# A change to a kernel

A Trainium2 kernel in raw Bass for eight cores. Each change is traced through the code before it is run; then its result is given, and at the end why.

## The inputs

From the reference program:

~~~python
kernel_name = 'mk_adj_resnorm_d1_adj_r2_6a1ece'
_drawn_inputs = setup_inputs
def setup_inputs(seed: int=0):
    np.random.seed(seed)
    _w = jnp.asarray
    def _rec_inputs():
        import jax
        import jax.numpy as jnp
        _gk = jax.random.key(seed)
        x = -9.806e-05 + 1 * jax.random.normal(jax.random.fold_in(_gk, 1), (8192, 128), jnp.float32)
        _a = jax.random.bernoulli(jax.random.fold_in(_gk, 2), 0.00195312, (8192, 8192))
        _a = jnp.logical_or(_a, jnp.eye(8192, dtype=bool))
        _af = _a.astype(jnp.float32)
        adj = _af
        return (x, adj)
    x, adj = _rec_inputs()
    def _L0_gnn_setup():
        import jax, jax.numpy as jnp
        import numpy as np
        N, F_IN, HEADS, F_OUT = (2048, 128, 4, 32)
        DENSITY = 0.05
        key = jax.random.key(seed)
        k_x, k_adj, k_w, k_as, k_ad, k_b = jax.random.split(key, 6)
        x = jax.random.normal(k_x, (N, F_IN), dtype=jnp.float32)
        adj = (jax.random.uniform(k_adj, (N, N)) < DENSITY).astype(jnp.float32)
        adj = jnp.maximum(adj, jnp.eye(N, dtype=jnp.float32))
        weight = jax.random.normal(k_w, (HEADS * F_OUT, F_IN), dtype=jnp.float32) * 0.1
        att_src = jax.random.normal(k_as, (1, HEADS, F_OUT), dtype=jnp.float32) * 0.1
        att_dst = jax.random.normal(k_ad, (1, HEADS, F_OUT), dtype=jnp.float32) * 0.1
        bias = jax.random.normal(k_b, (HEADS * F_OUT,), dtype=jnp.float32) * 0.1
        return {'x': x, 'adj_matrix': adj, 'weight': weight, 'att_src': att_src, 'att_dst': att_dst, 'bias': bias}
    _L0_gnn_all = _L0_gnn_setup()
    _L0_gnn_in = {k: v for k, v in _L0_gnn_all.items() if k in ('weight', 'att_src', 'att_dst', 'bias')}
    del _L0_gnn_all
    return {'x': x, 'adj': adj, 'L0_gnn_weight': _L0_gnn_in['weight'], 'L0_gnn_att_src': _L0_gnn_in['att_src'], 'L0_gnn_att_dst': _L0_gnn_in['att_dst'], 'L0_gnn_bias': _L0_gnn_in['bias']}
def setup_inputs(seed=0):
    import zlib
    import numpy as np
    out = dict(_drawn_inputs(seed))
    spreads = {}
    factors = {}
    for name, (base, spread) in spreads.items():
        noise = np.random.default_rng([zlib.crc32(name.encode()), seed]).standard_normal(out[name].shape)
        drawn = base * np.exp(spread * noise) if base else spread * noise
        out[name] = jnp.asarray(drawn.astype(out[name].dtype))
    for name, factor in factors.items():
        out[name] = (out[name] * factor).astype(out[name].dtype)
    return out
~~~

## The kernel

This version passes the check below. Parts that the changes do not touch are left out, as marked.

~~~python
import numpy as np
import concourse.bass as bass
from concourse import mybir
from contextlib import ExitStack
F32 = mybir.dt.float32
F16 = mybir.dt.float16
F8 = mybir.dt.float8e4
I32 = mybir.dt.int32
ALU = mybir.AluOpType
ACT = mybir.ActivationFunctionType
AX = mybir.AxisListType
CORES = 8
P = 128
UT = 2
def gat_residual_layernorm(nc, xT, x_own, adj, weights, att_cols, bias, out):
    FEAT, N = xT.shape
    OWN = x_own.shape[0]
    HEADS = 4
    PASSES = 2
    HP = HEADS // PASSES
    FO = FEAT // HEADS
    TILES = N // P
    BLKS = OWN // P
    UNITS = TILES // UT
    TOTAL = PASSES * UNITS
    VW = FO + 1
    PW = 2 * VW
    HALF = HP * PW
    RW = HP * VW
    SETS = HP + 1
    ROW = HEADS * VW
    BANK = 512
    MAXIMA = HEADS + 2
    HBANK = 4
    HBANKS = 4
    HSTEP = BANK // 2
    NMASK = 9
    EDGE = [1, 3]
    CH = 4
    CHUNKS = TILES // CH
    PART_TILES = [4, 4] + [8] * (TILES // 8 - 1) + [8] * (TILES // 8) * (PASSES - 1)
    PARTS = len(PART_TILES)
    PART_START = [sum(PART_TILES[:n]) for n in range(PARTS + 1)]
    PART_UNIT = [t // UT for t in PART_START]
    PART_OF = [max(n for n in range(PARTS) if PART_UNIT[n] <= k) for k in range(PASSES * (TILES // UT))]
    WIDE = max(PART_TILES)
    FIRST = PART_TILES[0]
    QC = FIRST * HP
    QU = UT * HP
    NF = 2
    NV = 3
    CAST_FROM = 10
    XLOADS = [512, 512, 1024, 1024, 1024, 1024, 1024, 1024, 512, 512]
    X_AHEAD = 3
    S_EARLY = 14
    DCOLS = ROW + HEADS
    SIGN_SHIFT = 3
    FLAG = 2.0 ** -5
    TOP = 2.0 ** 15
    EPS = 1e-5
    PAIRS = [(j, h) for h in range(HP) for j in range(UT)]
    DBC_AFTER = [1, 2]
    PIECE = BANK
    NEGATED_EARLY = 2
    EARLY_COMPARES = ((4, 0, 0), (5, 0, 1), (6, 1, 0), (7, 1, 1), (8, 2, 0), (9, 2, 1), (10, 3, 0), (11, 3, 1))
    EARLY_SIGNS = ((4, 0), (6, 0), (7, 1), (9, 1), (10, 2), (12, 2), (13, 3), (15, 3))
    FIRST_PACK = 13
    EARLY_UNITS = 4
    LEAD = 2
    ADJ_FIRST = 2
    X_BEFORE_ADJ = 6
    RES_BEHIND = 4
    ADJ_HALF = UNITS // 2
    WEIGHTS_AT = 10
    BIAS_AT = 26
    SUMS_AT = 1
    EARLY_SIGNED = 4
    FIRST_ENDS = 8
    ENDS_AT = 4
    WARM = 28
    WA_WARM = 8
    KEEP_WARM = 12
    GROUPS = [(0, 2), (2, 3), (5, 3)]
    SCALAR_NORMS = 2
    def vector_pairs(k):
        if k < UNITS:
            return PAIRS[:1] if k > 4 and k % 2 else PAIRS[:2]
        if k < UNITS + 5 or k >= TOTAL - 3:
            return PAIRS[:2]
        return PAIRS[:1] if k < UNITS + 14 or k % 2 else PAIRS[:2]
    def scalar_pairs(k):
        return [p for p in PAIRS if p not in vector_pairs(k)]
    ctx = ExitStack()
    with ctx:
        def sb(name, shape, dt):
            return ctx.enter_context(nc.sbuf_tensor(name, shape, dt))
        def sem(name):
            return ctx.enter_context(nc.semaphore(name))
# ... lines 99 to 101 left out
        def adj_unit(u):
            return adj_low[:, u, :, :] if u < ADJ_HALF else adj_high[:, u - ADJ_HALF, :, :]
# ... lines 104 to 106 left out
        d_bc = sb("d_bc", [P, HEADS, OWN], F32)
# ... lines 108 to 112 left out
        x_res = sb("x_res", [P, BLKS, FEAT], F32)
# ... lines 114 to 120 left out
        bias_bc = sb("bias_bc", [P, FEAT], F32)
        SC = PASSES * TILES * HP
# ... lines 123 to 139 left out
        ones = sb("ones", [MAXIMA, P], F32)
        zeros16 = sb("zeros16", [P, P], F16)
        warm = sb("warm", [P, 2], F32)
        w_in = sb("w_in", [P, 2, FEAT], F32)
        w_rhs = sb("w_rhs", [P, DCOLS], F32)
        w_heads = w_rhs[:, 0:ROW].rearrange("p (h v) -> p h v", h=HEADS)
        head_of = sb("head_of", [P, HEADS], F32)
        att_in = sb("att_in", [P, 2], F32)
        att = sb("att", [P, 2 * HEADS], F32)
        ps = ctx.enter_context(nc.psum_tensor("ps", [P, 8, BANK], F32))
        w_loaded = sem("w_loaded")
        att_loaded = sem("att_loaded")
        bias_loaded = sem("bias_loaded")
        res_loaded = sem("res_loaded")
        x_loaded = [sem(f"x_loaded{i}") for i in range(len(XLOADS))]
# ... lines 155 to 164 left out
        dbc_ready = sem("dbc_ready")
        dbc_scalar = sem("dbc_scalar")
        dbc_vector = sem("dbc_vector")
        h_ready = sem("h_ready")
        h_copied = sem("h_copied")
        s_copied = sem("s_copied")
        negated = sem("negated")
# ... lines 172 to 198 left out
        res_biased = sem("res_biased")
# ... lines 200 to 207 left out
        LAST = slice((PASSES - 1) * HP * FO, FEAT)
        def block_sums(b):
            return ps[:, b, 0:SETS * 2 * PW].rearrange("p (k c) -> p k c", k=SETS)
        def totals(own):
            return raw[:, own, HP, 0:RW].rearrange("p b (h v) -> p b h v", h=HP)
        def masked(own, k):
            return raw[:, own, 0:HP, k * VW:(k + 1) * VW]
        def weights_of(own, i):
            return (w_m[:, i * HP:(i + 1) * HP, own].rearrange("p h b -> p b h").unsqueeze(3)
                    .to_broadcast([P, own.stop - own.start, HP, VW]))
        def factors(n, t0, t1):
            return fbuf[:, n % NF, t0 * HP:t1 * HP, :, :].rearrange("p (t h) k v -> p t (h k v)", t=t1 - t0)
        block = ctx.enter_context(nc.Block())
        @block.sync
        def _(sp):
            sp.dma_start(att_in[:, :], att_cols).then_inc(att_loaded, 16)
            for i in range(len(XLOADS)):
                sp.dma_start(x_all[:, starts[i]:starts[i + 1]], xT[:, starts[i]:starts[i + 1]]).then_inc(x_loaded[i], 16)
            sp.dma_start(bias_bc[:, :], bias.partition_broadcast(P)).then_inc(bias_loaded, 16)
            sp.wait_ge(a_loaded[RES_BEHIND], 16)
            sp.dma_start(x_res[:, :, :], x_own.rearrange("(b p) f -> p b f", p=P)).then_inc(res_loaded, 16)
            out_t = out.rearrange("(b p) f -> p b f", p=P)
            scaled = 0
            for e, (b0, nb) in enumerate(GROUPS):
                if e < SCALAR_NORMS:
                    scaled += nb
                    sp.wait_ge(y_scaled, scaled)
                else:
                    sp.wait_ge(y_ready, e - SCALAR_NORMS + 1)
                sp.dma_start(out_t[:, b0:b0 + nb, :], y[:, b0:b0 + nb, :]).then_inc(out_stored, 16)
            sp.wait_ge(out_stored, 16 * len(GROUPS))
        @block.tensor
        def _(pe):
            def zero_products(n, bank):
                for _ in range(n):
                    nc.tensor.matmul(ps[:, bank, 0:P], zeros16[:, :], zeros16[:, :], start=True, stop=True)
            pe.wait_ge(zeros_ready, 1)
            zero_products(WARM, 1)
            pe.wait_ge(w_loaded, 16)
            pe.wait_ge(att_ready, 1)
            nc.tensor.matmul(ps[:, 0, 0:2 * HEADS], w_in[:, 0, :], att[:, :], start=True, stop=True).then_inc(wa_ready, 1)
            zero_products(WA_WARM, 1)
            pe.wait_ge(wa_copied, 1)
            def spread_target(i, bank):
                h, half = divmod(i, 2)
                nc.tensor.matmul(ps[:, bank, :], w_rhs[:, ROW + h:ROW + h + 1].to_broadcast([P, P]),
                                 x_all[:, half * PIECE:(half + 1) * PIECE], start=True, stop=True).then_inc(dbc_ready, 1)
            loads = 0
            for c in range(CHUNKS):
                while starts[loads] < (c + 1) * CH * P:
                    pe.wait_ge(x_loaded[loads], 16)
                    loads += 1
                if c >= HBANKS // 2:
                    pe.wait_ge(h_copied, c - HBANKS // 2 + 1)
                cols = DCOLS if c * CH < BLKS else ROW
                for j in range(CH):
                    t = c * CH + j
                    last = nc.tensor.matmul(ps[:, HBANK + (2 * c + j // 2) % HBANKS, j % 2 * HSTEP:j % 2 * HSTEP + cols],
                                            x_all[:, t * P:(t + 1) * P], w_rhs[:, 0:cols], start=True, stop=True)
                last.then_inc(h_ready, 1)
                if c in DBC_AFTER:
                    h = DBC_AFTER.index(c)
                    spread_target(2 * h, 2 - 2 * h)
                    spread_target(2 * h + 1, 3 - 2 * h)
            pe.wait_ge(dbc_scalar, 2)
            pe.wait_ge(dbc_vector, 2)
            spread_target(4, 2)
            pe.wait_ge(mx_ready, 1)
            nc.tensor.transpose(ps[0:MAXIMA, 0, 0:P], mx[:, :], ident[:, :]).then_inc(mxT_ready, 1)
            spread_target(5, 3)
            pe.wait_ge(diag_ready, 1)
            nc.tensor.matmul(ps[:, 1, 0:MAXIMA], ones[:, :], mx_diag[:, :], start=True, stop=True).then_inc(mxa_ready, 1)
            pe.wait_ge(h_copied, CHUNKS)
            spread_target(6, 6)
            spread_target(7, 7)
            zero_products(KEEP_WARM, 0)
            def open_block(i, b):
                if i:
                    pe.wait_ge(sums_out, b + 1)
                elif b == 2:
                    pe.wait_ge(dbc_scalar, 4)
                elif b == 6:
                    pe.wait_ge(dbc_vector, 3)
                elif b == 7:
                    pe.wait_ge(dbc_scalar, 5)
                nc.tensor.matmul(ps[:, b, 0:1], zeros16[:, :], zeros16[:, 0:1], start=True, stop=False, skip_group_check=True)
            def close_block(b):
                nc.tensor.matmul(ps[:, b, 0:1], zeros16[:, :], zeros16[:, 0:1],
                                 start=False, stop=True, skip_group_check=True).then_inc(sums_done, 1)
            def await_unit(k):
                if k < PART_UNIT[1]:
                    pe.wait_ge(first_lo, k + 1)
                elif k in PART_UNIT:
                    pe.wait_ge(lo_ready, PART_OF[k])
                pe.wait_ge(masks_ready, k + 1)
            def products(k, b):
                u = k % UNITS
# ... lines 305 to 333 left out
                    close_block(b)
        @block.scalar
        def _(act):
            act.dma_start(w_in[:, :, :], weights).then_inc(w_loaded, 16)
            act.wait_ge(consts_ready, 1)
            nc.scalar.activation(warm[:, 1:2], ident[:, 0:1], ACT.Exp)
            def sign(k, j, h):
                i, u = divmod(k, UNITS)
                at = (i * TILES + u * UT + j) * HP + h
                return nc.scalar.activation(mask8[:, k % NMASK, h, j, :], d_bc[:, i * HP + h, :],
                                            ACT.Sign, bias=s_all[:, at:at + 1], saturate=False)
            def copy_target(i, bank):
                h, half = divmod(i, 2)
                act.wait_ge(dbc_ready, i + 1)
                nc.scalar.copy(d_bc[:, h, half * PIECE:(half + 1) * PIECE], ps[:, bank, :]).then_inc(dbc_scalar, 1)
            turn = 0
            for c in range(CHUNKS):
                act.wait_ge(h_ready, c + 1)
                b0 = HBANK + 2 * c % HBANKS
                tiles = ps[:, b0:b0 + 2, :].rearrange("p b (t w) -> p (b t) w", t=2)
                if c * CH < BLKS:
                    nc.scalar.copy(d_col[:, :, c * CH:(c + 1) * CH].rearrange("p h t -> p t h"), tiles[:, :, ROW:DCOLS]).then_inc(dcol_copied, 1)
                nc.scalar.copy(hp[:, :, c * CH * RW:(c + 1) * CH * RW].rearrange("p s (t w) -> p t s w", t=CH),
                               tiles[:, :, 0:ROW].rearrange("p t (s w) -> p t s w", s=PASSES)).then_inc(h_copied, 1)
                if c in DBC_AFTER:
                    copy_target(2 * DBC_AFTER.index(c), 2 - 2 * DBC_AFTER.index(c))
                for at, k in EARLY_SIGNS:
                    if at == c:
                        j, h = scalar_pairs(k)[turn % 2]
                        act.wait_ge(s_copied, 2)
                        act.wait_ge(dbc_vector, h + 1)
                        act.wait_ge(dbc_scalar, h + 1)
                        last = sign(k, j, h)
                        if turn % 2:
                            last.then_inc(signs_ready, 1)
                        turn += 1
            copy_target(4, 2)
            copy_target(5, 3)
            act.wait_ge(shifted, 1)
            nc.scalar.activation(e12[:, 0:QC, 0], s_shift[:, 0:QC], ACT.Exp).then_inc(exps_ready, 1)
            nc.scalar.activation(e12[:, 0:QC, 1], s_shift[:, 0:QC], ACT.Exp, scale=0.2).then_inc(exps_ready, 1)
            def high_parts(n):
                if n >= NV:
                    act.wait_ge(units_done, PART_UNIT[n - NV + 1])
                act.wait_ge(f_ready, n)
                tiles = PART_TILES[n]
                nc.scalar.copy(vals[:, n % NV, 0, 0:tiles, :], factors(n, 0, tiles)).then_inc(hi_ready, 1)
            def signs(k):
                if k >= NMASK:
                    act.wait_ge(units_done, k - NMASK + 1)
                for j, h in scalar_pairs(k):
                    last = sign(k, j, h)
                last.then_inc(signs_ready, 1)
            def evacuate(b):
                act.wait_ge(sums_done, b + 1)
                nc.scalar.copy(raw[:, b, :, :], block_sums(b)).then_inc(sums_out, 1)
            for u in range(FIRST // UT):
                act.wait_ge(first_f, u + 1)
                nc.scalar.copy(vals[:, 0, 0, u * UT:(u + 1) * UT, :], factors(0, u * UT, (u + 1) * UT)).then_inc(first_hi, 1)
            copy_target(7, 7)
            act.wait_ge(shifted, 2)
            nc.scalar.activation(e12[:, QC:SC, 0], s_shift[:, QC:SC], ACT.Exp).then_inc(exps_ready, 1)
            nc.scalar.activation(e12[:, QC:SC, 1], s_shift[:, QC:SC], ACT.Exp, scale=0.2).then_inc(exps_ready, 1)
            high_parts(1)
            for k in range(EARLY_SIGNED, TOTAL):
                if k == UNITS:
                    act.wait_ge(dbc_vector, 3)
                signs(k)
                if k == EARLY_SIGNED:
                    high_parts(2)
                elif k + 3 in PART_UNIT[3:CAST_FROM]:
                    high_parts(PART_OF[k + 3])
                if k == WEIGHTS_AT + 1:
                    act.wait_ge(weights_shifted, 1)
                    nc.scalar.activation(w_m[:, :, :], w_m[:, :, :], ACT.Exp, scale=0.8).then_inc(weights_ready, 1)
                if k == UNITS + SUMS_AT:
                    for b in range(BLKS):
                        evacuate(b)
            def scale_group(e):
                b0, nb = GROUPS[e]
                act.wait_ge(nmean_ready, e + 1)
                for o in range(b0, b0 + nb):
                    nc.scalar.activation(y[:, o, :], y[:, o, :], ACT.Identity, bias=nmean[:, o:o + 1],
                                         scale=rstd[:, o:o + 1]).then_inc(y_scaled, 1)
# ... lines 418 to 425 left out
        def _(dve):
            steps = [0]
            def link(ins):
                steps[0] += 1
                ins.then_inc(dve_step, 1)
                dve.wait_ge(dve_step, steps[0])
            nc.vector.memset(zeros16[:, :], 0.0).then_inc(zeros_ready, 1)
            nc.vector.memset(ones[:, :], 1.0)
            nc.vector.memset(x_top[:, len(XLOADS):len(XLOADS) + 1], 1.0)
            dve.wait_ge(consts_ready, 1)
            dve.wait_ge(att_loaded, 16)
            for k in range(2):
                last = nc.vector.tensor_scalar(att[:, k * HEADS:(k + 1) * HEADS], head_of[:, :], att_in[:, k:k + 1], None, ALU.mult)
            last.then_inc(att_ready, 1)
            dve.wait_ge(w_loaded, 16)
            nc.vector.tensor_copy(w_heads[:, :, 0:FO], w_in[:, 1, :].rearrange("f (h v) -> f h v", h=HEADS))
            dve.wait_ge(wa_ready, 1)
            nc.vector.tensor_copy(w_heads[:, :, FO], ps[:, 0, 0:HEADS])
            nc.vector.tensor_copy(w_rhs[:, ROW:DCOLS], ps[:, 0, HEADS:2 * HEADS]).then_inc(wa_copied, 1)
            link(nc.vector.tensor_reduce(w_sum[:, :], w_in[:, 0, :], axis=AX.X, op=ALU.add, apply_absolute_value=True))
            nc.vector.tensor_scalar(mx[:, HEADS + 1:MAXIMA], w_sum[:, :], 1.0, None, ALU.max)
            s_tiles = s_all[:, :].rearrange("p (s t h) -> p s t h", s=PASSES, h=HP)
            s_in_hp = hq[:, :, FO].rearrange("p (s t h) -> p s t h", s=PASSES, h=HP)
            def largest_s(t0, t1, to):
                return nc.vector.tensor_reduce(s_part[:, :, to].rearrange("p (s h) -> p s h", s=PASSES),
                                               s_in_hp[:, :, t0:t1, :].rearrange("p s t h -> p s h t"), axis=AX.X, op=ALU.max)
# ... lines 452 to 458 left out
            def pack_unit(k):
                if k < UNITS:
                    dve.wait_ge(a_loaded[k], 16)
                dve.wait_ge(compared, k + 1)
                dve.wait_ge(signs_ready, k + 1)
                flags = mask_words[:, k % NMASK, :, :]
                adj_words = adj_unit(k % UNITS).rearrange("p j m -> p (j m)").bitcast(I32)
                nc.vector.scalar_tensor_tensor(flags, flags, SIGN_SHIFT,
                                               adj_words.unsqueeze(1).to_broadcast([P, HP, UT * OWN // 4]),
                                               ALU.logical_shift_right, ALU.bitwise_and).then_inc(masks_ready, 1)
            def negate_s(t0, t1, i):
                at = slice((i * TILES + t0) * HP, (i * TILES + t1) * HP)
                return nc.vector.tensor_scalar(neg_s[:, at], s_all[:, at], -1.0, None, ALU.mult)
            loads = 0
            for c in range(CHUNKS):
                while loads < len(XLOADS) and starts[loads] < min((c + X_AHEAD) * CH * P, N):
                    dve.wait_ge(x_loaded[loads], 16)
                    nc.vector.tensor_reduce(x_top[:, loads:loads + 1], x_all[:, starts[loads]:starts[loads + 1]], axis=AX.X,
                                            op=ALU.max, apply_absolute_value=True).then_inc(reduced, 1)
                    loads += 1
                dve.wait_ge(h_copied, c + 1)
                if c == CHUNKS - 1:
                    largest_s(S_EARLY * CH, TILES, 1).then_inc(reduced, 1)
                nc.vector.tensor_copy(s_tiles[:, :, c * CH:(c + 1) * CH, :], s_in_hp[:, :, c * CH:(c + 1) * CH, :]).then_inc(s_copied, 1)
                if c in DBC_AFTER:
                    h = DBC_AFTER.index(c)
                    dve.wait_ge(dbc_ready, 2 * h + 2)
                    nc.vector.tensor_copy(d_bc[:, h, PIECE:OWN], ps[:, 3 - 2 * h, :]).then_inc(dbc_vector, 1)
                if c == S_EARLY - 1:
                    largest_s(0, S_EARLY * CH, 0).then_inc(reduced, 1)
                if c == NEGATED_EARLY:
                    dve.wait_ge(s_copied, EARLY_UNITS * UT // CH)
                    negate_s(0, EARLY_UNITS * UT, 0).then_inc(negated, 1)
                for at, k, pair in EARLY_COMPARES:
                    if at == c:
                        dve.wait_ge(negated, 1)
                        j, h = vector_pairs(k)[pair]
                        dve.wait_ge(dbc_scalar, h + 1)
                        dve.wait_ge(dbc_vector, h + 1)
                        last = compare(k, [(j, h)])
                        if pair == len(vector_pairs(k)) - 1:
# ... lines 500 to 502 left out
                if c == CHUNKS - 2:
                    dve.wait_ge(reduced, len(XLOADS) + 1)
                    nc.vector.tensor_reduce(mx[:, HEADS:HEADS + 1], x_top[:, :], axis=AX.X, op=ALU.max)
            dve.wait_ge(reduced, len(XLOADS) + 2)
            nc.vector.tensor_reduce(mx[:, 0:HEADS], s_part[:, :, :], axis=AX.X, op=ALU.max).then_inc(mx_ready, 1)
            dve.wait_ge(s_copied, CHUNKS)
            negate_s(EARLY_UNITS * UT, TILES, 0)
            negate_s(0, TILES, 1).then_inc(negated, 1)
            dve.wait_ge(mxT_ready, 1)
            dve.wait_ge(scale_ready, 1)
# ... lines 513 to 515 left out
            def shift(maxima, t0, t1, passes):
                return nc.vector.tensor_tensor(
                    s_shift[:, :].rearrange("p (s t h) -> p s t h", s=PASSES, h=HP)[:, passes, t0:t1, :], s_tiles[:, passes, t0:t1, :],
                    maxima.rearrange("p (s h) -> p s h", s=PASSES)[:, passes, :].unsqueeze(2)
                    .to_broadcast([P, passes.stop - passes.start, t1 - t0, HP]), ALU.subtract)
            shift(ps[:, 1, 0:HEADS], 0, CH, slice(0, 1)).then_inc(shifted, 1)
            link(nc.vector.tensor_copy(mxa[:, :], ps[:, 1, 0:MAXIMA]))
            link(nc.vector.tensor_tensor(bound[:, :], mxa[:, HEADS:HEADS + 1], mxa[:, HEADS + 1:MAXIMA], ALU.mult))
# ... lines 524 to 532 left out
            def first_low_parts(u):
                tiles = slice(u * UT, (u + 1) * UT)
                dve.wait_ge(first_hi, u + 1)
                nc.vector.tensor_tensor(vals[:, 0, 1, tiles, :], factors(0, u * UT, (u + 1) * UT),
                                        vals[:, 0, 0, tiles, :], ALU.subtract).then_inc(first_lo, 1)
            first_low_parts(0)
            shift(mxa[:, 0:HEADS], CH, TILES, slice(0, 1))
            shift(mxa[:, 0:HEADS], 0, TILES, slice(1, PASSES)).then_inc(shifted, 1)
            first_low_parts(1)
            dve.wait_ge(dbc_ready, 7)
            nc.vector.tensor_copy(d_bc[:, 3, 0:PIECE], ps[:, 6, :]).then_inc(dbc_vector, 1)
            def low_parts(n):
                if n < CAST_FROM:
                    dve.wait_ge(hi_ready, n)
                else:
                    dve.wait_ge(hi_cast, 16 * (n - CAST_FROM + 1))
                tiles = PART_TILES[n]
                nc.vector.tensor_tensor(vals[:, n % NV, 1, 0:tiles, :], factors(n, 0, tiles),
                                        vals[:, n % NV, 0, 0:tiles, :], ALU.subtract).then_inc(lo_ready, 1)
            def product(n):
                if n == NF:
                    dve.wait_ge(first_lo, FIRST // UT)
                elif n > NF:
                    dve.wait_ge(lo_ready, n - NF)
                q = slice(PART_START[n] * HP, PART_START[n + 1] * HP)
                shape = [P, q.stop - q.start, 2, VW]
                nc.vector.tensor_tensor(fbuf[:, n % NF, 0:shape[1], :, :], hq[:, q, :].unsqueeze(2).to_broadcast(shape),
                                        e12[:, q, :].unsqueeze(3).to_broadcast(shape), ALU.mult).then_inc(f_ready, 1)
            def compare_unit(k):
                if k >= TOTAL:
                    return
                if k >= NMASK:
                    dve.wait_ge(units_done, k - NMASK + 1)
                if k == UNITS:
                    dve.wait_ge(dbc_scalar, 5)
                    dve.wait_ge(dbc_vector, 3)
                compare(k, vector_pairs(k)).then_inc(compared, 1)
            everything = slice(0, BLKS)
            first = y[:, :, 0:HP * FO].rearrange("p b (h v) -> p b h v", h=HP)
            def end_first_pass(at):
# ... lines 573 to 592 left out
                    dve.wait_ge(first_end, 5)
                    last = nc.vector.tensor_tensor(first, total[:, :, :, 0:FO], rden[:, :, :].unsqueeze(3).to_broadcast([P, BLKS, HP, FO]), ALU.mult)
                elif at == 6:
                    dve.wait_ge(res_biased, 1)
                    dve.wait_ge(first_end, 6)
                    last = nc.vector.tensor_tensor(y[:, :, 0:HP * FO], y[:, :, 0:HP * FO], x_res[:, :, 0:HP * FO], ALU.add)
                else:
# ... lines 600 to 604 left out
            nc.vector.tensor_scalar(e12[:, QC:SC, :], e12[:, QC:SC, :], hscale[:, :], None, ALU.mult).then_inc(exps_scaled, 1)
            dve.wait_ge(exps_scaled, 1)
            product(1)
            dve.wait_ge(negated, 2)
            pack_unit(1)
            low_parts(1)
            product(2)
            for k in range(2, TOTAL):
                compare_unit(k + LEAD)
                if k == WEIGHTS_AT:
                    dve.wait_ge(dcol_copied, BLKS // CH)
                    nc.vector.tensor_tensor(w_m[:, :, :], d_col[:, :, :], mxa[:, 0:HEADS].unsqueeze(2).to_broadcast([P, HEADS, BLKS]),
                                            ALU.add).then_inc(weights_shifted, 1)
                if k == BIAS_AT:
                    dve.wait_ge(bias_loaded, 16)
                    dve.wait_ge(res_loaded, 16)
                    nc.vector.tensor_tensor(x_res[:, :, :], x_res[:, :, :], bias_bc[:, :].unsqueeze(1).to_broadcast([P, BLKS, FEAT]),
                                            ALU.add).then_inc(res_biased, 1)
                if k + 1 in PART_UNIT[2:PARTS]:
                    n = PART_OF[k + 1]
                    low_parts(n)
# ... lines 626 to 632 left out
            def step(e, ins):
                done[0] += 1
                done_of[e] = done[0]
                ins.then_inc(final_step, 1)
            def after_step(e):
                dve.wait_ge(final_step, done_of[e])
            def own_of(e):
                b0, nb = GROUPS[e]
                return slice(b0, b0 + nb)
            def add_parts(e):
                own = own_of(e)
                dve.wait_ge(low_out, own.stop)
                sums = ps[:, own, 0:SETS * 2 * PW].rearrange("p b (k c) -> p b k c", k=SETS)
                step(e, nc.vector.tensor_tensor(raw[:, own, :, 0:PW], sums[:, :, :, 0:PW], raw[:, own, :, PW:2 * PW], ALU.add))
# ... lines 647 to 653 left out
            def weigh(e):
                own = own_of(e)
                after_step(e)
                step(e, nc.vector.tensor_tensor(totals(own), totals(own), weights_of(own, PASSES - 1), ALU.mult))
            def add_masked(e):
                own = own_of(e)
                after_step(e)
                step(e, nc.vector.tensor_tensor(totals(own), totals(own), masked(own, 1), ALU.add))
            def invert(e):
                own = own_of(e)
                after_step(e)
                step(e, nc.vector.reciprocal(rden[:, own, :], totals(own)[:, :, :, FO]))
# ... lines 666 to 670 left out
            def residual(e):
                own = own_of(e)
                after_step(e)
                step(e, nc.vector.tensor_tensor(y[:, own, LAST], y[:, own, LAST], x_res[:, own, LAST], ALU.add))
# ... lines 675 to 686 left out
            def add_eps(e):
                own = own_of(e)
                after_step(e)
                nc.vector.tensor_scalar(rstd[:, own], mv[:, own, 1], EPS, None, ALU.add).then_inc(var_ready, 1)
            def negate_mean(e):
                own = own_of(e)
                dve.wait_ge(rstd_ready, e + 1)
                nc.vector.scalar_tensor_tensor(nmean[:, own], mv[:, own, 0], -1.0, rstd[:, own], ALU.mult, ALU.mult).then_inc(nmean_ready, 1)
# ... lines 695 to 713 left out
        def _(pool):
            nc.gpsimd.memset(ident[:, :], 0.0)
            nc.gpsimd.memset(head_of[:, :], 1.0).then_inc(pool_const, 1)
            pool.wait_ge(pool_const, 1)
            nc.gpsimd.affine_select(out=ident[:, :], in_=ident[:, :], compare_op=ALU.not_equal, fill=1.0, base=0,
                                    pattern=[[-1, P]], channel_multiplier=1)
            nc.gpsimd.affine_select(out=head_of[:, :], in_=head_of[:, :], compare_op=ALU.is_ge, fill=0.0, base=0,
                                    pattern=[[-FO, HEADS]], channel_multiplier=1).then_inc(pool_const, 1)
            pool.wait_ge(pool_const, 2)
            nc.gpsimd.affine_select(out=head_of[:, :], in_=head_of[:, :], compare_op=ALU.is_ge, fill=0.0, base=FO - 1,
                                    pattern=[[FO, HEADS]], channel_multiplier=-1).then_inc(consts_ready, 1)
            nc.gpsimd.tensor_copy(mx_scale[:, :], ident[0:MAXIMA, 0:MAXIMA]).then_inc(pool_const, 1)
            pool.wait_ge(pool_const, 3)
            nc.gpsimd.tensor_scalar(mx_scale[:, HEADS:HEADS + 1], mx_scale[:, HEADS:HEADS + 1], 1.0 / TOP, None, ALU.mult).then_inc(scale_ready, 1)
            nc.gpsimd.memset(halfpow[:, :], -0.5).then_inc(half_ready, 1)
            def load(u):
                pool.dma_start(adj_unit(u), adj[u]).then_inc(a_loaded[u], 16)
            pool.wait_ge(x_loaded[X_BEFORE_ADJ], 16)
            for u in range(ADJ_FIRST):
                load(u)
            pool.wait_ge(x_loaded[len(XLOADS) - 1], 16)
            for u in range(ADJ_FIRST, ADJ_HALF):
                load(u)
            pool.wait_ge(s_copied, CHUNKS)
            nc.gpsimd.memset(hq[:, :, FO], 1.0).then_inc(ones_set, 1)
            pool.wait_ge(reduced, len(XLOADS))
            pool.wait_ge(h_ready, CHUNKS)
            pool.wait_ge(dbc_ready, 2 * HEADS)
            for u in range(ADJ_HALF, UNITS):
                load(u)
            for n in range(CAST_FROM, PARTS):
                pool.wait_ge(f_ready, n)
                pool.wait_ge(units_done, PART_UNIT[n - NV + 1])
                tiles = PART_TILES[n]
                pool.dma_start(vals[:, n % NV, 0, 0:tiles, :], factors(n, 0, tiles)).then_inc(hi_cast, 16)
            pool.wait_ge(half_ready, 1)
            for e, (b0, nb) in enumerate(GROUPS):
                pool.wait_ge(var_ready, e + 1)
                nc.gpsimd.tensor_tensor(rstd[:, b0:b0 + nb], rstd[:, b0:b0 + nb], halfpow[:, b0:b0 + nb], ALU.pow).then_inc(rstd_ready, 1)
_ORDER = ["xT", "x_own", "adj", "weights", "att", "bias"]
def kernel(x, adj, L0_gnn_weight, L0_gnn_att_src, L0_gnn_att_dst, L0_gnn_bias):
    import concourse.bacc as bacc
    from concourse.bass_utils import run_bass_kernel_spmd
    x, adj, weight = np.asarray(x), np.asarray(adj), np.asarray(L0_gnn_weight)
    n, feat = x.shape
    own = n // CORES
    common = {
        "weights": np.ascontiguousarray(np.stack([weight, weight.T], axis=1)),
        "att": np.ascontiguousarray(np.stack([np.asarray(L0_gnn_att_src).reshape(feat),
                                              np.asarray(L0_gnn_att_dst).reshape(feat)], axis=1)),
        "bias": np.ascontiguousarray(np.asarray(L0_gnn_bias)),
    }
    maps = []
    for c in range(CORES):
        mine = slice(c * own, (c + 1) * own)
        order = (np.arange(n) + c * own) % n
        a = adj[order, mine].reshape(n // (UT * P), UT, P, own).transpose(0, 2, 1, 3)
        maps.append(dict(common, xT=np.ascontiguousarray(x[order].T), x_own=np.ascontiguousarray(x[mine]),
                         adj=np.ascontiguousarray(a)))
    nc = bacc.Bacc("TRN2", target_bir_lowering=False, num_devices=1)
    args = [nc.dram_tensor(f"in_{name}", maps[0][name].shape, mybir.dt.from_np(maps[0][name].dtype), kind="ExternalInput").ap()
            for name in _ORDER]
    args.append(nc.dram_tensor("out", (own, feat), F32, kind="ExternalOutput").ap())
    gat_residual_layernorm(nc, *args)
    r = run_bass_kernel_spmd(nc, [{f"in_{name}": a for name, a in m.items()} for m in maps], core_ids=list(range(CORES)))
    return np.concatenate([r.results[c]["out"] for c in range(CORES)], axis=0)
~~~

## The check

Each version is built for the chip and then run in the instruction-level simulator with its race detector on. The run must end, and the outputs must be finite and agree with the reference within bounds. A version can fail by a data race, a semaphore race, a deadlock, NaN or inf, wrong values, a read of memory that it has not written, or a refusal by the build. The simulator fills memory that was never written with NaN and refuses most reads of bytes that still belong to an earlier tile. The race detector takes semaphore waits and drains, with what follows from them, as order. Queue order serves between TensorE's matmuls and transposes, except in the row-tile case below; on another engine it does not order a compute instruction's write after an earlier compute instruction's read, whatever the distance. It also counts as data races, when nothing orders them, two engines on one PSUM bank and 32-partition quadrant, reads included; two matmuls from different row tiles of one tiling mode into one bank and quadrant; and two Pool instructions in which different Q7 cores both read or both write the same 16 partitions, the cores being counted from each operand's start partition. A wait on an engine's compute instruction covers its earlier compute instructions. Most reads of SBUF or PSUM bytes last written under another tensor's name are refused, padding included.

## Change 1, to the kernel above

~~~diff
--- before.py
+++ after.py
@@ -12,7 +12,7 @@
 CORES = 8
 P = 128
 UT = 2
-def gat_residual_layernorm(nc, xT, x_own, adj, weights, att_cols, bias, out):
+def gat_residual_layernorm(nc, xT, x_own, adj, weights, bias, out):
     FEAT, N = xT.shape
     OWN = x_own.shape[0]
     HEADS = 4
@@ -31,8 +31,7 @@
     ROW = HEADS * VW
     BANK = 512
     MAXIMA = HEADS + 2
-    HBANK = 4
-    HBANKS = 4
+    HBANKS = (4, 6, 2)
     HSTEP = BANK // 2
     NMASK = 9
     EDGE = [1, 3]
@@ -59,22 +58,23 @@
     TOP = 2.0 ** 15
     EPS = 1e-5
     PAIRS = [(j, h) for h in range(HP) for j in range(UT)]
-    DBC_AFTER = [1, 2]
+    DBC_AFTER = [-1, 1]
     PIECE = BANK
-    NEGATED_EARLY = 2
-    EARLY_COMPARES = ((4, 0, 0), (5, 0, 1), (6, 1, 0), (7, 1, 1), (8, 2, 0), (9, 2, 1), (10, 3, 0), (11, 3, 1))
-    EARLY_SIGNS = ((4, 0), (6, 0), (7, 1), (9, 1), (10, 2), (12, 2), (13, 3), (15, 3))
+    S_CHUNKS = 2
+    S_COPIES = [2, 4, 6, 14, 16]
+    NEGATED_AT = [2, 4, 6]
+    EARLY_COMPARES = ((2, 0, 0), (3, 0, 1), (4, 1, 0), (5, 1, 1), (6, 2, 0), (7, 2, 1), (8, 3, 0), (9, 3, 1))
+    EARLY_SIGNS = ((2, 0), (3, 0), (5, 1), (6, 1), (7, 2), (8, 2), (9, 3), (11, 3))
     FIRST_PACK = 13
     EARLY_UNITS = 4
     LEAD = 2
     ADJ_FIRST = 2
     X_BEFORE_ADJ = 6
-    RES_BEHIND = 4
+    RES_BEHIND = 29
     ADJ_HALF = UNITS // 2
     WEIGHTS_AT = 10
-    BIAS_AT = 26
+    BIAS_BEHIND = 11
     SUMS_AT = 1
-    EARLY_SIGNED = 4
     FIRST_ENDS = 8
     ENDS_AT = 4
     WARM = 28
@@ -84,7 +84,7 @@
     SCALAR_NORMS = 2
     def vector_pairs(k):
         if k < UNITS:
-            return PAIRS[:1] if k > 4 and k % 2 else PAIRS[:2]
+            return PAIRS[:1] if k >= EARLY_UNITS and k % 2 else PAIRS[:2]
         if k < UNITS + 5 or k >= TOTAL - 3:
             return PAIRS[:2]
         return PAIRS[:1] if k < UNITS + 14 or k % 2 else PAIRS[:2]
@@ -140,15 +140,15 @@
         ones = sb("ones", [MAXIMA, P], F32)
         zeros16 = sb("zeros16", [P, P], F16)
         warm = sb("warm", [P, 2], F32)
-        w_in = sb("w_in", [P, 2, FEAT], F32)
+        w_att = sb("w_att", [P, 2 * FEAT + 2], F32)
+        w_in = w_att[:, 0:2 * FEAT].rearrange("p (k f) -> p k f", k=2)
+        att_in = w_att[:, 2 * FEAT:2 * FEAT + 2]
         w_rhs = sb("w_rhs", [P, DCOLS], F32)
         w_heads = w_rhs[:, 0:ROW].rearrange("p (h v) -> p h v", h=HEADS)
         head_of = sb("head_of", [P, HEADS], F32)
-        att_in = sb("att_in", [P, 2], F32)
         att = sb("att", [P, 2 * HEADS], F32)
         ps = ctx.enter_context(nc.psum_tensor("ps", [P, 8, BANK], F32))
         w_loaded = sem("w_loaded")
-        att_loaded = sem("att_loaded")
         bias_loaded = sem("bias_loaded")
         res_loaded = sem("res_loaded")
         x_loaded = [sem(f"x_loaded{i}") for i in range(len(XLOADS))]
@@ -220,7 +220,6 @@
         block = ctx.enter_context(nc.Block())
         @block.sync
         def _(sp):
-            sp.dma_start(att_in[:, :], att_cols).then_inc(att_loaded, 16)
             for i in range(len(XLOADS)):
                 sp.dma_start(x_all[:, starts[i]:starts[i + 1]], xT[:, starts[i]:starts[i + 1]]).then_inc(x_loaded[i], 16)
             sp.dma_start(bias_bc[:, :], bias.partition_broadcast(P)).then_inc(bias_loaded, 16)
@@ -253,43 +252,53 @@
                 nc.tensor.matmul(ps[:, bank, :], w_rhs[:, ROW + h:ROW + h + 1].to_broadcast([P, P]),
                                  x_all[:, half * PIECE:(half + 1) * PIECE], start=True, stop=True).then_inc(dbc_ready, 1)
             loads = 0
+            while starts[loads] < 2 * PIECE:
+                pe.wait_ge(x_loaded[loads], 16)
+                spread_target(loads, 2 + loads)
+                loads += 1
             for c in range(CHUNKS):
                 while starts[loads] < (c + 1) * CH * P:
                     pe.wait_ge(x_loaded[loads], 16)
                     loads += 1
-                if c >= HBANKS // 2:
-                    pe.wait_ge(h_copied, c - HBANKS // 2 + 1)
+                if c == 2:
+                    pe.wait_ge(dbc_scalar, 1)
+                    pe.wait_ge(dbc_vector, 1)
+                if c >= len(HBANKS):
+                    pe.wait_ge(h_copied, c - len(HBANKS) + 1)
                 cols = DCOLS if c * CH < BLKS else ROW
                 for j in range(CH):
                     t = c * CH + j
-                    last = nc.tensor.matmul(ps[:, HBANK + (2 * c + j // 2) % HBANKS, j % 2 * HSTEP:j % 2 * HSTEP + cols],
+                    last = nc.tensor.matmul(ps[:, HBANKS[c % len(HBANKS)] + j // 2, j % 2 * HSTEP:j % 2 * HSTEP + cols],
                                             x_all[:, t * P:(t + 1) * P], w_rhs[:, 0:cols], start=True, stop=True)
                 last.then_inc(h_ready, 1)
                 if c in DBC_AFTER:
                     h = DBC_AFTER.index(c)
                     spread_target(2 * h, 2 - 2 * h)
                     spread_target(2 * h + 1, 3 - 2 * h)
+            pe.wait_ge(h_copied, CHUNKS - 2)
+            spread_target(4, 6)
             pe.wait_ge(dbc_scalar, 2)
             pe.wait_ge(dbc_vector, 2)
-            spread_target(4, 2)
             pe.wait_ge(mx_ready, 1)
             nc.tensor.transpose(ps[0:MAXIMA, 0, 0:P], mx[:, :], ident[:, :]).then_inc(mxT_ready, 1)
-            spread_target(5, 3)
+            spread_target(5, 7)
             pe.wait_ge(diag_ready, 1)
             nc.tensor.matmul(ps[:, 1, 0:MAXIMA], ones[:, :], mx_diag[:, :], start=True, stop=True).then_inc(mxa_ready, 1)
-            pe.wait_ge(h_copied, CHUNKS)
-            spread_target(6, 6)
-            spread_target(7, 7)
+            pe.wait_ge(h_copied, CHUNKS - 1)
+            spread_target(6, 2)
+            spread_target(7, 3)
             zero_products(KEEP_WARM, 0)
             def open_block(i, b):
                 if i:
                     pe.wait_ge(sums_out, b + 1)
                 elif b == 2:
+                    pe.wait_ge(dbc_vector, 3)
+                elif b == 3:
+                    pe.wait_ge(dbc_scalar, 5)
+                elif b == 4:
+                    pe.wait_ge(h_copied, CHUNKS)
+                elif b == 6:
                     pe.wait_ge(dbc_scalar, 4)
-                elif b == 6:
-                    pe.wait_ge(dbc_vector, 3)
-                elif b == 7:
-                    pe.wait_ge(dbc_scalar, 5)
                 nc.tensor.matmul(ps[:, b, 0:1], zeros16[:, :], zeros16[:, 0:1], start=True, stop=False, skip_group_check=True)
             def close_block(b):
                 nc.tensor.matmul(ps[:, b, 0:1], zeros16[:, :], zeros16[:, 0:1],
@@ -334,7 +343,7 @@
                     close_block(b)
         @block.scalar
         def _(act):
-            act.dma_start(w_in[:, :, :], weights).then_inc(w_loaded, 16)
+            act.dma_start(w_att[:, :], weights).then_inc(w_loaded, 16)
             act.wait_ge(consts_ready, 1)
             nc.scalar.activation(warm[:, 1:2], ident[:, 0:1], ACT.Exp)
             def sign(k, j, h):
@@ -346,10 +355,11 @@
                 h, half = divmod(i, 2)
                 act.wait_ge(dbc_ready, i + 1)
                 nc.scalar.copy(d_bc[:, h, half * PIECE:(half + 1) * PIECE], ps[:, bank, :]).then_inc(dbc_scalar, 1)
-            turn = 0
+            copy_target(0, 2)
+            turn = [0] * TOTAL
             for c in range(CHUNKS):
                 act.wait_ge(h_ready, c + 1)
-                b0 = HBANK + 2 * c % HBANKS
+                b0 = HBANKS[c % len(HBANKS)]
                 tiles = ps[:, b0:b0 + 2, :].rearrange("p b (t w) -> p (b t) w", t=2)
                 if c * CH < BLKS:
                     nc.scalar.copy(d_col[:, :, c * CH:(c + 1) * CH].rearrange("p h t -> p t h"), tiles[:, :, ROW:DCOLS]).then_inc(dcol_copied, 1)
@@ -359,16 +369,16 @@
                     copy_target(2 * DBC_AFTER.index(c), 2 - 2 * DBC_AFTER.index(c))
                 for at, k in EARLY_SIGNS:
                     if at == c:
-                        j, h = scalar_pairs(k)[turn % 2]
-                        act.wait_ge(s_copied, 2)
+                        j, h = scalar_pairs(k)[turn[k]]
+                        turn[k] += 1
+                        act.wait_ge(s_copied, k * UT // CH // S_CHUNKS + 1)
                         act.wait_ge(dbc_vector, h + 1)
                         act.wait_ge(dbc_scalar, h + 1)
                         last = sign(k, j, h)
-                        if turn % 2:
+                        if turn[k] == len(scalar_pairs(k)):
                             last.then_inc(signs_ready, 1)
-                        turn += 1
-            copy_target(4, 2)
-            copy_target(5, 3)
+            copy_target(4, 6)
+            copy_target(5, 7)
             act.wait_ge(shifted, 1)
             nc.scalar.activation(e12[:, 0:QC, 0], s_shift[:, 0:QC], ACT.Exp).then_inc(exps_ready, 1)
             nc.scalar.activation(e12[:, 0:QC, 1], s_shift[:, 0:QC], ACT.Exp, scale=0.2).then_inc(exps_ready, 1)
@@ -390,19 +400,18 @@
             for u in range(FIRST // UT):
                 act.wait_ge(first_f, u + 1)
                 nc.scalar.copy(vals[:, 0, 0, u * UT:(u + 1) * UT, :], factors(0, u * UT, (u + 1) * UT)).then_inc(first_hi, 1)
-            copy_target(7, 7)
+            copy_target(7, 3)
             act.wait_ge(shifted, 2)
             nc.scalar.activation(e12[:, QC:SC, 0], s_shift[:, QC:SC], ACT.Exp).then_inc(exps_ready, 1)
             nc.scalar.activation(e12[:, QC:SC, 1], s_shift[:, QC:SC], ACT.Exp, scale=0.2).then_inc(exps_ready, 1)
             high_parts(1)
-            for k in range(EARLY_SIGNED, TOTAL):
+            for k in range(EARLY_UNITS, TOTAL):
                 if k == UNITS:
                     act.wait_ge(dbc_vector, 3)
                 signs(k)
-                if k == EARLY_SIGNED:
-                    high_parts(2)
-                elif k + 3 in PART_UNIT[3:CAST_FROM]:
-                    high_parts(PART_OF[k + 3])
+                for n in range(2, CAST_FROM):
+                    if k == max(PART_UNIT[n] - 3, EARLY_UNITS + n - 2):
+                        high_parts(n)
                 if k == WEIGHTS_AT + 1:
                     act.wait_ge(weights_shifted, 1)
                     nc.scalar.activation(w_m[:, :, :], w_m[:, :, :], ACT.Exp, scale=0.8).then_inc(weights_ready, 1)
@@ -433,11 +442,10 @@
             nc.vector.memset(ones[:, :], 1.0)
             nc.vector.memset(x_top[:, len(XLOADS):len(XLOADS) + 1], 1.0)
             dve.wait_ge(consts_ready, 1)
-            dve.wait_ge(att_loaded, 16)
+            dve.wait_ge(w_loaded, 16)
             for k in range(2):
                 last = nc.vector.tensor_scalar(att[:, k * HEADS:(k + 1) * HEADS], head_of[:, :], att_in[:, k:k + 1], None, ALU.mult)
             last.then_inc(att_ready, 1)
-            dve.wait_ge(w_loaded, 16)
             nc.vector.tensor_copy(w_heads[:, :, 0:FO], w_in[:, 1, :].rearrange("f (h v) -> f h v", h=HEADS))
             dve.wait_ge(wa_ready, 1)
             nc.vector.tensor_copy(w_heads[:, :, FO], ps[:, 0, 0:HEADS])
@@ -466,9 +474,14 @@
                 nc.vector.scalar_tensor_tensor(flags, flags, SIGN_SHIFT,
                                                adj_words.unsqueeze(1).to_broadcast([P, HP, UT * OWN // 4]),
                                                ALU.logical_shift_right, ALU.bitwise_and).then_inc(masks_ready, 1)
+            def copy_s(n):
+                chunks = slice((0 if n == 0 else S_COPIES[n - 1]) * CH, S_COPIES[n] * CH)
+                return nc.vector.tensor_copy(s_tiles[:, :, chunks, :], s_in_hp[:, :, chunks, :]).then_inc(s_copied, 1)
             def negate_s(t0, t1, i):
                 at = slice((i * TILES + t0) * HP, (i * TILES + t1) * HP)
                 return nc.vector.tensor_scalar(neg_s[:, at], s_all[:, at], -1.0, None, ALU.mult)
+            dve.wait_ge(dbc_ready, 2)
+            nc.vector.tensor_copy(d_bc[:, 0, PIECE:OWN], ps[:, 3, :]).then_inc(dbc_vector, 1)
             loads = 0
             for c in range(CHUNKS):
                 while loads < len(XLOADS) and starts[loads] < min((c + X_AHEAD) * CH * P, N):
@@ -479,19 +492,21 @@
                 dve.wait_ge(h_copied, c + 1)
                 if c == CHUNKS - 1:
                     largest_s(S_EARLY * CH, TILES, 1).then_inc(reduced, 1)
-                nc.vector.tensor_copy(s_tiles[:, :, c * CH:(c + 1) * CH, :], s_in_hp[:, :, c * CH:(c + 1) * CH, :]).then_inc(s_copied, 1)
+                if c + 1 in S_COPIES:
+                    copy_s(S_COPIES.index(c + 1))
                 if c in DBC_AFTER:
                     h = DBC_AFTER.index(c)
                     dve.wait_ge(dbc_ready, 2 * h + 2)
                     nc.vector.tensor_copy(d_bc[:, h, PIECE:OWN], ps[:, 3 - 2 * h, :]).then_inc(dbc_vector, 1)
                 if c == S_EARLY - 1:
                     largest_s(0, S_EARLY * CH, 0).then_inc(reduced, 1)
-                if c == NEGATED_EARLY:
-                    dve.wait_ge(s_copied, EARLY_UNITS * UT // CH)
-                    negate_s(0, EARLY_UNITS * UT, 0).then_inc(negated, 1)
+                if c + 1 in NEGATED_AT:
+                    n = NEGATED_AT.index(c + 1)
+                    dve.wait_ge(s_copied, n + 1)
+                    negate_s(0 if n == 0 else S_COPIES[n - 1] * CH, S_COPIES[n] * CH, 0).then_inc(negated, 1)
                 for at, k, pair in EARLY_COMPARES:
                     if at == c:
-                        dve.wait_ge(negated, 1)
+                        dve.wait_ge(negated, k * UT // CH // S_CHUNKS + 1)
                         j, h = vector_pairs(k)[pair]
                         dve.wait_ge(dbc_scalar, h + 1)
                         dve.wait_ge(dbc_vector, h + 1)
@@ -505,8 +520,8 @@
                     nc.vector.tensor_reduce(mx[:, HEADS:HEADS + 1], x_top[:, :], axis=AX.X, op=ALU.max)
             dve.wait_ge(reduced, len(XLOADS) + 2)
             nc.vector.tensor_reduce(mx[:, 0:HEADS], s_part[:, :, :], axis=AX.X, op=ALU.max).then_inc(mx_ready, 1)
-            dve.wait_ge(s_copied, CHUNKS)
-            negate_s(EARLY_UNITS * UT, TILES, 0)
+            dve.wait_ge(s_copied, len(S_COPIES))
+            negate_s(S_COPIES[len(NEGATED_AT) - 1] * CH, TILES, 0)
             negate_s(0, TILES, 1).then_inc(negated, 1)
             dve.wait_ge(mxT_ready, 1)
             dve.wait_ge(scale_ready, 1)
@@ -540,7 +555,7 @@
             shift(mxa[:, 0:HEADS], 0, TILES, slice(1, PASSES)).then_inc(shifted, 1)
             first_low_parts(1)
             dve.wait_ge(dbc_ready, 7)
-            nc.vector.tensor_copy(d_bc[:, 3, 0:PIECE], ps[:, 6, :]).then_inc(dbc_vector, 1)
+            nc.vector.tensor_copy(d_bc[:, 3, 0:PIECE], ps[:, 2, :]).then_inc(dbc_vector, 1)
             def low_parts(n):
                 if n < CAST_FROM:
                     dve.wait_ge(hi_ready, n)
@@ -559,7 +574,7 @@
                 nc.vector.tensor_tensor(fbuf[:, n % NF, 0:shape[1], :, :], hq[:, q, :].unsqueeze(2).to_broadcast(shape),
                                         e12[:, q, :].unsqueeze(3).to_broadcast(shape), ALU.mult).then_inc(f_ready, 1)
             def compare_unit(k):
-                if k >= TOTAL:
+                if k < EARLY_UNITS or k >= TOTAL:
                     return
                 if k >= NMASK:
                     dve.wait_ge(units_done, k - NMASK + 1)
@@ -593,7 +608,7 @@
                     dve.wait_ge(first_end, 5)
                     last = nc.vector.tensor_tensor(first, total[:, :, :, 0:FO], rden[:, :, :].unsqueeze(3).to_broadcast([P, BLKS, HP, FO]), ALU.mult)
                 elif at == 6:
-                    dve.wait_ge(res_biased, 1)
+                    dve.wait_ge(res_biased, 16)
                     dve.wait_ge(first_end, 6)
                     last = nc.vector.tensor_tensor(y[:, :, 0:HP * FO], y[:, :, 0:HP * FO], x_res[:, :, 0:HP * FO], ALU.add)
                 else:
@@ -605,7 +620,7 @@
             nc.vector.tensor_scalar(e12[:, QC:SC, :], e12[:, QC:SC, :], hscale[:, :], None, ALU.mult).then_inc(exps_scaled, 1)
             dve.wait_ge(exps_scaled, 1)
             product(1)
-            dve.wait_ge(negated, 2)
+            dve.wait_ge(negated, len(NEGATED_AT) + 1)
             pack_unit(1)
             low_parts(1)
             product(2)
@@ -615,11 +630,6 @@
                     dve.wait_ge(dcol_copied, BLKS // CH)
                     nc.vector.tensor_tensor(w_m[:, :, :], d_col[:, :, :], mxa[:, 0:HEADS].unsqueeze(2).to_broadcast([P, HEADS, BLKS]),
                                             ALU.add).then_inc(weights_shifted, 1)
-                if k == BIAS_AT:
-                    dve.wait_ge(bias_loaded, 16)
-                    dve.wait_ge(res_loaded, 16)
-                    nc.vector.tensor_tensor(x_res[:, :, :], x_res[:, :, :], bias_bc[:, :].unsqueeze(1).to_broadcast([P, BLKS, FEAT]),
-                                            ALU.add).then_inc(res_biased, 1)
                 if k + 1 in PART_UNIT[2:PARTS]:
                     n = PART_OF[k + 1]
                     low_parts(n)
@@ -734,7 +744,7 @@
             pool.wait_ge(x_loaded[len(XLOADS) - 1], 16)
             for u in range(ADJ_FIRST, ADJ_HALF):
                 load(u)
-            pool.wait_ge(s_copied, CHUNKS)
+            pool.wait_ge(s_copied, len(S_COPIES))
             nc.gpsimd.memset(hq[:, :, FO], 1.0).then_inc(ones_set, 1)
             pool.wait_ge(reduced, len(XLOADS))
             pool.wait_ge(h_ready, CHUNKS)
@@ -746,11 +756,16 @@
                 pool.wait_ge(units_done, PART_UNIT[n - NV + 1])
                 tiles = PART_TILES[n]
                 pool.dma_start(vals[:, n % NV, 0, 0:tiles, :], factors(n, 0, tiles)).then_inc(hi_cast, 16)
+                if n == BIAS_BEHIND:
+                    pool.wait_ge(bias_loaded, 16)
+                    pool.wait_ge(res_loaded, 16)
+                    pool.dma_start(x_res[:, :, :], bias_bc[:, :].unsqueeze(1).to_broadcast([P, BLKS, FEAT]),
+                                   accum_op=ALU.add).then_inc(res_biased, 16)
             pool.wait_ge(half_ready, 1)
             for e, (b0, nb) in enumerate(GROUPS):
                 pool.wait_ge(var_ready, e + 1)
                 nc.gpsimd.tensor_tensor(rstd[:, b0:b0 + nb], rstd[:, b0:b0 + nb], halfpow[:, b0:b0 + nb], ALU.pow).then_inc(rstd_ready, 1)
-_ORDER = ["xT", "x_own", "adj", "weights", "att", "bias"]
+_ORDER = ["xT", "x_own", "adj", "weights", "bias"]
 def kernel(x, adj, L0_gnn_weight, L0_gnn_att_src, L0_gnn_att_dst, L0_gnn_bias):
     import concourse.bacc as bacc
     from concourse.bass_utils import run_bass_kernel_spmd
@@ -758,9 +773,8 @@
     n, feat = x.shape
     own = n // CORES
     common = {
-        "weights": np.ascontiguousarray(np.stack([weight, weight.T], axis=1)),
-        "att": np.ascontiguousarray(np.stack([np.asarray(L0_gnn_att_src).reshape(feat),
-                                              np.asarray(L0_gnn_att_dst).reshape(feat)], axis=1)),
+        "weights": np.ascontiguousarray(np.concatenate([weight, weight.T, np.asarray(L0_gnn_att_src).reshape(feat, 1),
+                                                        np.asarray(L0_gnn_att_dst).reshape(feat, 1)], axis=1)),
         "bias": np.ascontiguousarray(np.asarray(L0_gnn_bias)),
     }
     maps = []
~~~

### Trace

1. The diff, hunk by hunk.
   - The `att_cols` argument is dropped. `HBANKS` becomes (4, 6, 2) and `DBC_AFTER` becomes [-1, 1].
   - `S_COPIES`, `NEGATED_AT` and new early-compare and early-sign schedules appear. `RES_BEHIND` is 29 and `BIAS_BEHIND` is 11.
   - `vector_pairs` uses `EARLY_UNITS`. `w_att` holds the weights and both attention columns, and `att_loaded` goes.
   - SP loses the attention load. PE spreads targets 0 and 1 before the chunks, h rotates over three bank pairs, and the targets at the end and the `open_block` waits move.
   - ACT takes `copy_target(0, 2)` first, counts `turn` per unit, reads new banks, and selects `high_parts` by another rule.
   - DVE waits `w_loaded` earlier, copies s in five groups, negates in four, and reads target 6 from bank 2. `compare_unit` skips k below 4.
   - The bias add moves to a Pool accumulating DMA, with `res_biased` at 16. Pool waits `len(S_COPIES)`. The host packs `weights`.

2. Packed weights. `weights` is [128, 128+128+1+1] = [128, 258], and `w_att` is [P, 2*128+2] = [P, 258]. Columns 0..127 are weight, 128..255 are weight.T, and 256 and 257 are the source and destination columns. That matches `w_in[:, 0, :]`, `w_in[:, 1, :]` and `att_in[:, k:k+1]`. DVE waits `w_loaded` before its first read of `att_in`, and PE also waits it. Both printed users of `att_loaded` are gone. `_ORDER` has five names plus out, which matches the signature.

3. First targets on PE. `starts` is 0, 512, 1024, so the new while loop runs for loads 0 and 1: `spread_target(0, 2)` and `spread_target(1, 3)`. Each waits its own `x_loaded`, and `w_rhs` is covered by `pe.wait_ge(wa_copied, 1)`. `dbc_ready` reaches 2. ACT waits 1 and reads bank 2. DVE waits 2 and reads bank 3 into `d_bc[:, 0, 512:1024]`. Could DVE's wait form a cycle? PE needs only `zeros_ready`, `att_ready` and `wa_copied` from DVE, which are issued before it, so it does not.

4. h banks. c=0 uses 4,5; c=1 uses 6,7; c=2 uses 2,3; c=3 uses 4,5 after `h_copied` 1; c=8 uses 2,3 after `h_copied` 6, meaning chunks 0..5 are out, and chunk 5 was the previous user of 2,3. c=15 uses 4,5 after 13, and chunk 12 was its predecessor. At c=2 the target readers are covered by `dbc_scalar` 1 and `dbc_vector` 1. ACT's `b0` follows the same table.

5. Targets 2 and 3. After c=1, `index(1)` is 1, so the banks are 0 and 1. Bank 0's earlier DVE reads precede `wa_copied`, and bank 1 held only PE products. ACT copies bank 0 at `dbc_ready` 3 (`dbc_scalar` 2), and DVE copies bank 1 at 4 (`dbc_vector` 2). The entry -1 never equals c; its copies are the explicit ones before the loops.

6. Late targets. Chunk 13 used 6,7, chunk 14 used 2,3 and chunk 15 used 4,5. `h_copied` 14 frees 6 and 7 for targets 4 and 5. `dbc_scalar` 2 and `dbc_vector` 2 free 0 and 1 for the transpose and the maxima. `h_copied` 15 frees 2 and 3 for targets 6 and 7. The readers agree: ACT (4,6), (5,7), (7,3), and DVE reads bank 2 at `dbc_ready` 7. Does ACT block on target 5 while DVE needs ACT for `mx_ready`? ACT issues the copy of chunk 15 before `copy_target(4, 6)`, so DVE gets its 16 and PE proceeds.

7. Opening the blocks. Bank 2 waits `dbc_vector` 3, the DVE copy of target 6. Bank 3 waits `dbc_scalar` 5, which counts 0,2,4,5,7. Bank 4 waits `h_copied` 16, which also serves 5 if blocks open upwards. Bank 6 waits `dbc_scalar` 4, meaning targets 4 and 5 are both out, which serves 7. The earlier full `h_copied` wait is thus replaced. The block order lies in partly omitted lines. Can the earlier wait on `dbc_vector` 3 deadlock? DVE reaches that copy after `first_low_parts(1)`, which needs `first_hi` from ACT. ACT needs `first_f` from DVE, and none of the printed waits there requires a product. `dbc_ready` 7 is issued before any `open_block`.

8. s copies. They occur at c=1,3,5,13,15, for tiles 0:8, 8:16, 16:24, 24:56, 56:64, each after `h_copied` c+1. All 64 tiles are covered, and `s_copied` ends at 5. Pool's memset of `hq[:, :, FO]` waits 5. Both `largest_s` calls (c=13, and c=15 ahead of the last copy) are earlier DVE instructions, hence covered.

9. Negation. c=1 negates 0:8, c=3 negates 8:16 and c=5 negates 16:24; then come 24:64 and pass 1, so `negated` is 4. The final wait is `len(NEGATED_AT) + 1` = 4, before `compare_unit(4)`. Early compares touch units 0..3, which are tiles 0..7. The formula `k * UT // CH // S_CHUNKS + 1` gives 1 for k=0 and for k=3 (6//4//2 = 0), and group one holds tiles 0..7. Later groups write disjoint columns.

10. Early signs and compares. For units 0..3 the scalar pairs are (0,1) and (1,1), so h=1 and ACT waits `dbc_vector` 2 and `dbc_scalar` 2. At ACT c=2, DVE's c=1 work needs only `h_copied` 2 and `dbc_ready` 4, so no cycle forms. `turn[k]` goes 0, 1, and the increment comes at 2: `signs_ready` rises at c=3, 6, 8, 11, in unit order. Vector pairs are h=0, available from c=2. `vector_pairs(4)` is still two pairs because 4 is even. The new guard on `compare_unit` skips only units the early table has done; the printed calls start at 4.

11. `high_parts`. `PART_UNIT` is 0,2,4,8,12,...,32 at n=9. The rule gives n=2 at k=4, n=3 at k=5, n=4 at k=9, n=9 at k=29. These are the same places as before, once each, so `hi_ready` counts hold.

12. The bias DMA. It is on Pool, so accumulation is legal for SWDGE. Both operands are fp32 in SBUF, dim 0 is 128 partitions, the source repeats with step 0, and each destination element is named once. The Trainium skill's DMA page warns that nothing holds the accumulated bytes against other accesses. Here the load of `x_res` is awaited through `res_loaded` 16 and the bias through `bias_loaded` 16. The printed readers are at==6, after `res_biased` 16, and `residual`, later on DVE. The removed DVE add took its waits along, and they reappear on Pool. n=11 lies in range(10, 17).

13. Could that placement hang? SP waits `a_loaded[29]`. Pool issues all 32 adjacency loads before the cast loop, so `res_loaded` arrives. Pool needs `f_ready` 11 and `units_done` 32 (`PART_UNIT[9]`), while DVE waits `res_biased` inside `end_first_pass`. The line that calls it, and the one issuing `product(11)`, are omitted. The pattern `low_parts(1)`, `product(2)` puts product 11 near k=35, and `ENDS_AT` of 4 suggests that the pass end starts near k=36. Nothing printed contradicts that order.

14. Aliasing of x. Pool still waits `reduced`, `h_ready` 16 and `dbc_ready` 8 before the second adjacency half. All eight targets and all h matmuls are PE reads of `x_all`, so those counts still cover them.

15. Weighing. Every bank handover, count and new operand closes on a printed line. The riskiest new access is the accumulation into `x_res`, closed by `pool.wait_ge(res_loaded, 16)` and `dve.wait_ge(res_biased, 16)`. What remains open is the omitted block order and the `end_first_pass` placement. The forecast is a pass.

Verdict before the run: it passes the check (chance of passing: 85 in 100).

### Result

The version passed the check.

## Why change 1 passed

A near version deadlocked:

~~~text
DeadlockException: Deadlock detected!
simulate(): machine quiescent with 54 timeline(s) still parked — deadlock:
  core 0 I-3551: parked on SemWait { wait: SyncWait { sync_type: semaphore, id: 176, ant_name: Some("f_ready"), wait_mode: sem_ge_imm, wait_value: Some(4), wait_reg: None }, receive_overhead_ns: 8 }
  core 0 I-3999: parked on SemWait { wait: SyncWait { sync_type: semaphore, id: 177, ant_name: Some("hi_ready"), wait_mode: sem_ge_imm, wait_value: Some(3), wait_reg: None }, receive_overhead_ns: 7 }
[cut]
~~~

From that version to this one (the hunks that bear on the fault; 8 others are left out):

~~~diff
--- before.py
+++ after.py
@@ -65,8 +64,8 @@
     S_COPIES = [2, 4, 6, 14, 16]
     NEGATED_AT = [2, 4, 6]
-    EARLY_COMPARES = ((2, 0, 0), (3, 0, 1), (4, 1, 0), (5, 1, 1), (6, 2, 0), (7, 2, 1), (8, 3, 0), (9, 3, 1), (10, 4, 0), (11, 4, 1), (12, 5, 0), (13, 5, 1))
-    EARLY_SIGNS = ((2, 0), (3, 0), (5, 1), (6, 1), (7, 2), (8, 2), (9, 3), (11, 3), (12, 4), (13, 4), (14, 5), (15, 5))
+    EARLY_COMPARES = ((2, 0, 0), (3, 0, 1), (4, 1, 0), (5, 1, 1), (6, 2, 0), (7, 2, 1), (8, 3, 0), (9, 3, 1))
+    EARLY_SIGNS = ((2, 0), (3, 0), (5, 1), (6, 1), (7, 2), (8, 2), (9, 3), (11, 3))
     FIRST_PACK = 13
-    EARLY_UNITS = 6
+    EARLY_UNITS = 4
     LEAD = 2
     ADJ_FIRST = 2
@@ -405,8 +410,7 @@
                     act.wait_ge(dbc_vector, 3)
                 signs(k)
-                if k == EARLY_UNITS:
-                    high_parts(2)
-                elif k + 3 in PART_UNIT[3:CAST_FROM]:
-                    high_parts(PART_OF[k + 3])
+                for n in range(2, CAST_FROM):
+                    if k == max(PART_UNIT[n] - 3, EARLY_UNITS + n - 2):
+                        high_parts(n)
                 if k == WEIGHTS_AT + 1:
                     act.wait_ge(weights_shifted, 1)
~~~

The place most likely to break is the hand-off of value parts between ACT and DVE. `PART_UNIT` begins 0, 2, 4, 8, 12. In the near version ACT's loop starts at `EARLY_UNITS = 6`. It takes `high_parts(2)` at k=6, and the `elif k + 3 in PART_UNIT[3:CAST_FROM]` would take part 3 at k=5, a trip that never happens. At k=9 ACT enters `high_parts(4)` and parks on `f_ready` 4. Only parts 1 and 2 have raised `hi_ready`, so `low_parts(3)` parks DVE on `hi_ready` 3 and product 4 is never issued. These are the two waits in the message. That it names ACT and DVE is read from the code.

This version holds by `if k == max(PART_UNIT[n] - 3, EARLY_UNITS + n - 2)`. It gives k=4 for n=2, k=5 for n=3, k=9 for n=4 and k=29 for n=9, so each part is taken once, in order. `EARLY_UNITS = 4` alone would also restore k=5 under the old test (not run), which is what protected the original kernel. The new bank rotation does not enter the fault. The deciding rule comes from the code: a count reaches n only if every earlier increment is issued. Nothing in the fault is peculiar to the simulator, so the near version would likely hang on a chip too (not run).

The trace in hindsight. The forecast was right. Step 11 decided it: it evaluated the new rule at n=2, 3, 4 and 9 and concluded "once each, so `hi_ready` counts hold", which is exactly what the near version broke. It did not ask what a later `EARLY_UNITS` start would skip. Step 7 left the block order open and step 13 guessed from omitted lines that product 11 and the `end_first_pass` call come in a workable order. The pass settles both doubts for the simulator: the run neither raced on the banks nor stopped on `res_biased`.

To carry over. When a change moves the first trip of a loop that triggers numbered work by matching the loop index, list the trigger index of every number and check that each lies at or after the new start, since one skipped part can park the other engine on its count.
